# A change to a kernel

A Trainium2 kernel in Tile for eight cores. Each change is traced through the code before it is run; then its result is given, and at the end why.

## The inputs

From the reference program:

~~~python
kernel_name = 'mk_seq_preln_d1_jaxref_r8_e00280'
~~~

The reference program's inputs, by name, type and shape, before any split over the cores:

~~~text
L0_attn_x: bfloat16 [4, 1024, 128]
L0_attn_w_qkv: bfloat16 [128, 384]
L0_attn_b_qkv: bfloat16 [384]
L0_attn_w_out: bfloat16 [128, 128]
L0_attn_b_out: bfloat16 [128]
L0_attn_w1_rpe: bfloat16 [1, 32]
L0_attn_b1_rpe: bfloat16 [32]
L0_attn_w2_rpe: bfloat16 [32, 16]
L0_attn_b2_rpe: bfloat16 [16]
L0_ffn_router_w: bfloat16 [8, 128]
L0_ffn_w_gate: bfloat16 [8, 128, 256]
L0_ffn_w_up: bfloat16 [8, 128, 256]
L0_ffn_w_down: bfloat16 [8, 256, 128]
~~~

## The kernel

This version passes the check below.

~~~python
import contextlib
import numpy as np
import concourse.bass as bass
from concourse import mybir
F32 = mybir.dt.float32
BF16 = mybir.dt.bfloat16
U32 = mybir.dt.uint32
ACT = mybir.ActivationFunctionType
ALU = mybir.AluOpType
ET = mybir.EngineType
H = 16
LMAX = float(np.log1p(1023.0))
POOL_UNITS = (0, 10, 12)
POOL_AV = (3, 13, 15)
TR = 896
NW = 640
def input_shard_spec():
    return {}
def _bf16(a):
    import ml_dtypes
    return np.asarray(a, np.float32).astype(ml_dtypes.bfloat16)
def _consts(nc):
    def grp(off):
        r = np.concatenate([np.arange(NW) + off, np.arange(NW) + 512 + off]).astype(np.float32)
        rel = (np.sign(r) * np.log1p(np.abs(r))).astype(np.float32)
        return np.repeat(rel.reshape(2, 1, NW), 32, axis=1).reshape(64, NW)
    r = np.arange(2048, dtype=np.float32) - 1023
    rels = (np.sign(r) * np.log1p(np.abs(r))).astype(np.float32).reshape(1, 2048)
    relc = np.concatenate([grp(-511), grp(-1023), grp(1)], axis=0)
    hm = np.zeros((128, 16), np.float32)
    for h in range(H):
        hm[8 * h : 8 * h + 8, h] = 1.0 / np.sqrt(8.0)
    pack = np.concatenate(
        [np.eye(128, dtype=np.float32), hm, np.tile(np.arange(8, dtype=np.float32), (128, 1))], axis=1
    )
    z = np.zeros((128, 128))
    return (
        nc.inline_tensor(np.ascontiguousarray(relc), name="relc"),
        nc.inline_tensor(np.ascontiguousarray(pack), name="cpack"),
        nc.inline_tensor(rels, name="rels"),
        nc.inline_tensor(_bf16(np.concatenate([np.eye(128), np.eye(128)[::-1], z, np.eye(128), z], axis=1)), name="identb"),
    )
def _rep(ap, n):
    return bass.AP(ap.tensor, ap.offset, [[0, n]] + [list(d) for d in ap.ap])
def kernel(tc, ins, outs):
    nc = tc.nc
    out = outs[0]
    x = ins["L0_attn_x"]
    xf = x.rearrange("b t c -> (b t) c")
    relc_d, cpack_d, rels_d, identb_d = _consts(nc)
    fr_d = nc.dram_tensor("fr", [16, 2048], F32)
    eg_d = [nc.dram_tensor("eg0", [32, NW], BF16), nc.dram_tensor("eg1", [32, NW], BF16)]
    with contextlib.ExitStack() as es:
        cst = es.enter_context(tc.tile_pool(name="cst", bufs=1))
        wk = es.enter_context(tc.tile_pool(name="wk", bufs=3))
        pp = es.enter_context(tc.tile_pool(name="pp", bufs=20))
        pq = es.enter_context(tc.tile_pool(name="pq", bufs=6))
        ps = es.enter_context(tc.tile_pool(name="ps", bufs=3, space=bass.MemoryType.PSUM))
        pm = es.enter_context(tc.tile_pool(name="pm", bufs=1, space=bass.MemoryType.PSUM))
        po = es.enter_context(tc.tile_pool(name="po", bufs=1, space=bass.MemoryType.PSUM))
        es.enter_context(tc.manual_schedule(engines={ET.DVE, ET.Pool, ET.SP}))
        def psS(dtype=F32):
            return ps.tile([128, 1024 if dtype == F32 else 2048], dtype, tag="S", name="S")
        def psM(dtype=F32):
            return pm.tile([128, 512 if dtype == F32 else 1024], dtype, tag="M", name="M")
        def ct(shape, dtype, name):
            return cst.tile(shape, dtype, name=name)
        relo = ct([64, NW], F32, "relo")
        relt = ct([128, NW], F32, "relt")
        xt = ct([128, 8, 128], BF16, "xt")
        pid = nc.sync.partition_id()
        half = pid % 2
        t0 = pid * 512
        t1 = (pid // 2) * 1024 + (512 - half * 512)
        nc.sync.dma_start(out=xt[:, 0, :], in_=xf[bass.ds(t0, 128), :])
        nc.sync.dma_start(
            out=xt[:, 1:4, :], in_=xf[bass.ds(t0 + 128, 384), :].rearrange("(n p) c -> p n c", p=128)
        )
        nc.sync.dma_start(
            out=xt[:, 4:8, :], in_=xf[bass.ds(t1, 512), :].rearrange("(n p) c -> p n c", p=128)
        )
        nc.sync.dma_start(out=relt[64:128, :], in_=relc_d[bass.ds(half * 64 + 64, 64), :])
        wout = ct([128, 128], BF16, "wout")
        bout = ct([1, 128], BF16, "bout")
        rwb = ct([128, 8], BF16, "rwb")
        nc.sync.dma_start(out=wout[:], in_=ins["L0_attn_w_out"][:, :])
        nc.sync.dma_start(out=bout[:], in_=ins["L0_attn_b_out"].rearrange("(o c) -> o c", o=1))
        nc.sync.dma_start(out=rwb[:], in_=ins["L0_ffn_router_w"].rearrange("e d -> d e"))
        w1c = ct([128, 1], BF16, "w1c")
        b1c = ct([128, 1], BF16, "b1c")
        w2c = ct([128, 16], BF16, "w2c")
        b2c = ct([32, 1], BF16, "b2c")
        wqkv = ct([128, 384], BF16, "wqkv")
        identbj = ct([128, 640], BF16, "identb_s")
        bqk = ct([128, 3], BF16, "bqk")
        nc.scalar.dma_start(out=relo[:], in_=relc_d[0:64, :])
        nc.scalar.dma_start(out=w1c[:], in_=_rep(ins["L0_attn_w1_rpe"].rearrange("o h -> h o"), 4))
        nc.scalar.dma_start(out=b1c[:], in_=_rep(ins["L0_attn_b1_rpe"].rearrange("(h o) -> h o", o=1), 4))
        warm = ct([1, 2], F32, "warm")
        warm2 = ct([1, 2], F32, "warm2")
        nc.vector.memset(warm[:], 0.5)
        nc.scalar.activation(out=warm2[:], in_=warm[:], func=ACT.Exp)
        nc.scalar.dma_start(out=wqkv[:], in_=ins["L0_attn_w_qkv"][:, :])
        nc.scalar.dma_start(out=bqk[:], in_=ins["L0_attn_b_qkv"].rearrange("(k p) -> p k", p=128))
        identb = identbj[:, 0:128]
        identj = identbj[:, 128:256]
        nc.gpsimd.dma_start(out=identbj[:, 0:256], in_=identb_d[:, 0:256])
        nc.gpsimd.dma_start(out=w2c[:], in_=_rep(ins["L0_attn_w2_rpe"][:, :], 4))
        nc.gpsimd.dma_start(out=b2c[:], in_=_rep(ins["L0_attn_b2_rpe"].rearrange("(h o) -> h o", o=1), 2))
        nhalf = ct([128, 8], F32, "nhalf")
        nc.vector.memset(nhalf[:], -0.5)
        inve = ct([128, 2], F32, "inve")
        nc.vector.memset(inve[:], float(np.exp(-1.0)))
        ones1 = ct([1, 128], BF16, "ones1")
        nc.vector.memset(ones1[:], 1.0)
        w2b = ct([128, 2, 16], F32, "w2b")
        nc.vector.memset(w2b[:], 0.0)
        vaug = ct([128, 8, H, 9], BF16, "vaug")
        nc.vector.memset(vaug[:], 1.0)
        w1f = ct([128, 1], F32, "w1f")
        b1f = ct([128, 1], F32, "b1f")
        b2f = ct([32, 1], F32, "b2f")
        w2h = ct([128, 2, 16], BF16, "w2h")
        cpack = ct([128, 152], F32, "cpack_s")
        nc.gpsimd.dma_start(out=cpack[:], in_=cpack_d[:, :])
        warmp = ct([1, 2], F32, "warmp")
        nc.gpsimd.tensor_tensor(out=warmp[:], in0=warm[:], in1=warm[:], op=ALU.pow)
        identf = cpack[:, 0:128]
        hmask = cpack[:, 128:144]
        iota8 = cpack[:, 144:152]
        nc.vector.tensor_copy(out=w1f[:], in_=w1c[:])
        nc.vector.tensor_copy(out=b1f[:], in_=b1c[:])
        def rpe_weights():
            for c in range(4):
                s = slice(32 * c, 32 * c + 32)
                nc.vector.tensor_copy(out=w2b[s, c % 2, :], in_=w2c[s, :])
            nc.vector.tensor_copy(out=b2f[:], in_=b2c[:])
            nc.gpsimd.tensor_copy(out=w2h[:], in_=w2b[:])
        hid = ct([128, NW], F32, "hid")
        egs = [ct([32, NW], BF16, "egs0"), ct([32, NW], BF16, "egs1")]
        tab = [ct([128, H, TR], BF16, "tab0"), ct([128, H, TR], BF16, "tab1")]
        def bias_hid(reg, rel):
            s = slice(64 * reg, 64 * reg + 64)
            nc.scalar.activation(out=hid[s, :], in_=rel, func=ACT.Relu, scale=w1f[s, :], bias=b1f[s, :])
        def bias_mm0(f, a, b):
            for c in range(a, b):
                nc.tensor.matmul(
                    out=f[0:32, 128 * c : 128 * c + 128],
                    lhsT=w2b[0:64].rearrange("p a b -> p (a b)"),
                    rhs=hid[0:64, 128 * c : 128 * c + 128],
                    start=True,
                    stop=True,
                )
        hhi = ct([128, NW], BF16, "hhi")
        hlo = ct([128, NW], BF16, "hlo")
        def bias_split():
            s = slice(64, 128)
            nc.gpsimd.tensor_copy(out=hhi[s, :], in_=hid[s, :])
            nc.gpsimd.tensor_tensor(out=hlo[s, :], in0=hid[s, :], in1=hhi[s, :], op=ALU.subtract)
        def bias_mm_split(a, b):
            s = slice(64, 128)
            f = psM()
            for i, hh in enumerate((hhi, hlo)):
                nc.tensor.matmul(
                    out=f[0:32, 0 : b - a],
                    lhsT=w2h[s].rearrange("p a b -> p (a b)"),
                    rhs=hh[s, a:b],
                    start=(i == 0),
                    stop=(i == 1),
                )
            return f
        def bias_exp(reg, f, a=0, b=NW):
            nc.scalar.activation(out=egs[reg][:, a:b], in_=f[0:32, 0 : b - a], func=ACT.Exp, bias=b2f[:])
        def bias_out(reg):
            (nc.sync, nc.scalar)[reg].dma_start(out=eg_d[reg][:, :], in_=egs[reg][:])
        def table(reg, c0, c1, h0=0, h1=H):
            g = c0 // 512
            src = eg_d[reg][16 * g + h0 : 16 * g + h1, c0 - 512 * g : c1 - 512 * g]
            src = bass.AP(src.tensor, src.offset, [[1, 128]] + [list(d) for d in src.ap])
            nc.sync.dma_start(out=tab[reg][:, h0:h1, c0:c1], in_=src)
        st = ct([128, 8, 6], F32, "st")
        mv = ct([128, 8, 2], F32, "mv")
        ve = ct([128, 8], F32, "ve")
        rstd = ct([128, 8], F32, "rstd")
        xn = ct([128, 8, 128], BF16, "xn")
        xnT = ct([128, 1024], BF16, "xnT")
        def ln_bn(n):
            nc.vector.bn_stats(out=st[:, n, :], in_=xt[:, n, :])
            nc.vector.bn_aggr(out=mv[:, n, :], in_=st[:, n, :])
        def ln_rstd(a, b):
            nc.vector.tensor_scalar(
                out=ve[:, a:b], in0=mv[:, a:b, 1], scalar1=1e-5, scalar2=None, op0=ALU.add
            )
            nc.gpsimd.tensor_tensor(out=rstd[:, a:b], in0=ve[:, a:b], in1=nhalf[:, a:b], op=ALU.pow)
        def ln_apply(a, b):
            for n in range(a, b):
                nc.vector.tensor_scalar(
                    out=xn[:, n, :],
                    in0=xt[:, n, :],
                    scalar1=mv[:, n, 0:1],
                    scalar2=rstd[:, n : n + 1],
                    op0=ALU.subtract,
                    op1=ALU.mult,
                )
        def ln_transpose(a, b):
            tp = psM(BF16)
            for n in range(a, b):
                nc.tensor.transpose(out=tp[:, 128 * (n - a) : 128 * (n - a) + 128], in_=xn[:, n, :], identity=identj)
            return tp
        KT = ct([128, 1024], BF16, "KT")
        qT = ct([128, 512], BF16, "qT")
        qexp = ct([128, H, 4, 128], BF16, "qexp")
        bf = ct([128, 1], F32, "bf")
        gmask = ct([128, 32], F32, "gmask")
        def mm_k(ps_, a, b):
            nc.tensor.matmul(out=ps_, lhsT=wqkv[:, 128:256], rhs=xnT[:, 128 * a : 128 * b], start=True, stop=True)
        def mm_q(ps_, a, b):
            nc.tensor.matmul(out=ps_, lhsT=wqkv[:, 0:128], rhs=xnT[:, 128 * a : 128 * b], start=True, stop=True)
        def mm_v(ps_, a, b):
            for n in range(a, b):
                nc.tensor.matmul(
                    out=ps_[:, 128 * (n - a) : 128 * (n - a) + 128],
                    lhsT=xnT[:, 128 * n : 128 * n + 128],
                    rhs=wqkv[:, 256:384],
                    start=True,
                    stop=True,
                )
        def ev_q(ps_, a, b):
            n = b - a
            nc.scalar.activation(
                out=qT[:, 128 * a : 128 * b].rearrange("p (n c) -> p n c", n=n),
                in_=ps_.rearrange("p (n c) -> p n c", n=n)[:, :, ::-1],
                func=ACT.Identity,
                bias=bf[:],
            )
        def ev_v(ps_, a, b):
            nc.scalar.copy(
                out=vaug[:, a:b, :, 0:8].rearrange("p n h d -> p (n h) d"),
                in_=ps_.rearrange("p (m d) -> p m d", d=8),
            )
        def q_mask(h, a, b, eng=None):
            o_ = qexp[:, h, a:b, :].rearrange("p n c -> p (n c)")
            i_ = qT[:, 128 * a : 128 * b]
            if eng is nc.scalar:
                nc.scalar.activation(out=o_, in_=i_, func=ACT.Copy, scale=hmask[:, h : h + 1])
            else:
                (eng or nc.vector).tensor_scalar(
                    out=o_, in0=i_, scalar1=hmask[:, h : h + 1], scalar2=None, op0=ALU.mult
                )
        O_tiles = {}
        gens = []
        pend_mul, pend_av, pend_pool = [], [], []
        def kb_of(kp_, k):
            return (3, 7)[kp_ // 2] - 2 * (kp_ % 2) - k
        def unit_qk(qt, kp_, k, o):
            S = psS()
            kb = kb_of(kp_, k)
            for i in range(2):
                nc.tensor.matmul(
                    out=S[:, 512 * i : 512 * i + 512],
                    lhsT=KT[:, 128 * kb : 128 * kb + 128],
                    rhs=qexp[:, 8 * o + 4 * i : 8 * o + 4 * i + 4, qt, :],
                    start=True,
                    stop=True,
                )
            return S
        def unit_exp(qt, kp_, k, o, S):
            P = pp.tile([128, 8, 128], BF16, tag="P", name="P")
            nc.scalar.activation(out=P[:], in_=S[:], func=ACT.Exp)
            pend_mul.append(((qt, kp_, k, o), P))
        def do_mul(pool=False):
            key, P = pend_mul.pop(-1 if pool else 0)
            qt, kp_, k, o = key
            c0 = 128 * (qt + 2 * (kp_ % 2) + k)
            (nc.gpsimd if pool else nc.vector).tensor_tensor(
                out=P[:], in0=P[:], in1=tab[kp_ // 2][:, 8 * o : 8 * o + 8, c0 : c0 + 128], op=ALU.mult
            )
            (pend_pool if pool else pend_av).append((key, P))
        av_count = {}
        def do_av(pend=None):
            (qt, kp_, k, o), P2 = (pend or pend_av).pop(0)
            if qt not in O_tiles:
                O_tiles[qt] = po.tile([128, H, 9], F32, tag="O", name="O")
                av_count[qt] = 0
            O = O_tiles[qt]
            for hh in range(8):
                h = 8 * o + hh
                nc.tensor.matmul(
                    out=O[:, h, :],
                    lhsT=P2[:, hh, :],
                    rhs=vaug[:, kb_of(kp_, k), h, :],
                    start=(av_count[qt] == 0 and hh == 0),
                    stop=(av_count[qt] >= 14),
                    skip_group_check=True,
                )
            av_count[qt] += 1
            if av_count[qt] == 16:
                gens.append(head(qt))
        x2s = ct([128, 4, 128], F32, "x2s")
        x2h = ct([128, 4, 2, 128], BF16, "x2h")
        xTb = ct([128, 4, 128], BF16, "xTb")
        xg = ct([128, 8, 4, 128], BF16, "xg")
        def head(qt):
            O = O_tiles.pop(qt)
            on = wk.tile([128, H, 8], BF16, name="on")
            norm(O, on[:])
            yield from head_rest(qt, on[:].rearrange("p h d -> p (h d)"), xt[:, qt, :])
        def norm(O, on):
            rec = wk.tile([128, H], F32, name="rec")
            nc.vector.reciprocal(out=rec[:], in_=O[:, :, 8])
            nc.vector.tensor_tensor(
                out=on,
                in0=O[:, :, 0:8],
                in1=rec[:].rearrange("p (h o) -> p h o", o=1).to_broadcast([128, H, 8]),
                op=ALU.mult,
            )
        def head_rest(qt, on, xres):
            t1 = psM(BF16)
            nc.tensor.transpose(out=t1[:, 0:128], in_=on, identity=identb)
            yield
            onT = wk.tile([128, 128], BF16, name="onT")
            if qt < 3:
                nc.vector.tensor_copy(out=onT[:], in_=t1[:, 0:128])
            else:
                nc.scalar.copy(out=onT[:], in_=t1[:, 0:128])
            yp = psM()
            nc.tensor.matmul(out=yp[:, 0:128], lhsT=onT[:], rhs=wout[:], start=True, stop=False)
            nc.tensor.matmul(out=yp[:, 0:128], lhsT=ones1[:], rhs=brow2[:, 0, :], start=False, stop=False)
            nc.tensor.matmul(out=yp[:, 0:128], lhsT=ones1[:], rhs=brow2[:, 1, :], start=False, stop=True)
            yield
            x2 = x2s[:, qt, :]
            nc.vector.tensor_tensor(out=x2, in0=yp[:, 0:128], in1=xres, op=ALU.add)
            st2 = wk.tile([128, 6], F32, name="st2")
            mv2 = wk.tile([128, 2], F32, name="mv2")
            nc.vector.bn_stats(out=st2[:], in_=x2)
            nc.vector.bn_aggr(out=mv2[:], in_=st2[:])
            rs2 = wk.tile([128, 1], F32, name="rs2")
            ve2 = wk.tile([128, 1], F32, name="ve2")
            nc.vector.tensor_scalar(out=ve2[:], in0=mv2[:, 1:2], scalar1=1e-5, scalar2=None, op0=ALU.add)
            nc.gpsimd.tensor_tensor(out=rs2[:], in0=ve2[:], in1=nhalf[:, 0:1], op=ALU.pow)
            yield
            xn2 = wk.tile([128, 128], F32, name="xn2")
            nc.vector.tensor_scalar(
                out=xn2[:], in0=x2, scalar1=mv2[:, 0:1], scalar2=rs2[:], op0=ALU.subtract, op1=ALU.mult
            )
            t2 = psM()
            nc.tensor.transpose(out=t2[:, 0:128], in_=xn2[:], identity=identf)
            yield
            xTf = wk.tile([128, 128], F32, name="xTf")
            if qt < 3:
                nc.vector.tensor_copy(out=xTf[:], in_=t2[:, 0:128])
            else:
                nc.scalar.copy(out=xTf[:], in_=t2[:, 0:128])
            nc.gpsimd.tensor_copy(out=xTb[:, qt, :], in_=xTf[:])
            lp = psM()
            nc.tensor.matmul(out=lp[:, 0:8], lhsT=xTf[:], rhs=rwf[:], start=True, stop=True)
            yield
            lg = wk.tile([128, 8], F32, name="lg")
            nc.vector.tensor_copy(out=lg[:], in_=lp[:, 0:8])
            mx = wk.tile([128, 8], F32, name="mx")
            ix = wk.tile([128, 8], U32, name="ix")
            nc.vector.max(out=mx[:], in_=lg[:])
            nc.vector.max_index(out=ix[:], in_max=mx[:], in_values=lg[:])
            ex = wk.tile([128, 2], F32, name="ex")
            nc.gpsimd.tensor_tensor(out=ex[:], in0=inve[:], in1=mx[:, 0:2], op=ALU.pow)
            ixf = wk.tile([128, 2], F32, name="ixf")
            nc.gpsimd.tensor_copy(out=ixf[:], in_=ix[:, 0:2])
            yield
            nc.gpsimd.tensor_copy(out=x2h[:, qt, 0, :], in_=x2)
            nc.gpsimd.tensor_tensor(out=x2h[:, qt, 1, :], in0=x2, in1=x2h[:, qt, 0, :], op=ALU.subtract)
            sg = wk.tile([128, 2], F32, name="sg")
            sm = wk.tile([128, 1], F32, name="sm")
            nc.vector.tensor_scalar(out=sg[:], in0=ex[:], scalar1=1.0, scalar2=None, op0=ALU.add)
            nc.vector.reciprocal(out=sg[:], in_=sg[:])
            nc.vector.scalar_tensor_tensor(
                out=sm[:], in0=sg[:, 0:1], scalar=1e-10, in1=sg[:, 1:2], op0=ALU.add, op1=ALU.add
            )
            nc.vector.reciprocal(out=sm[:], in_=sm[:])
            ve = nc.vector
            ve.tensor_scalar(out=sg[:], in0=sg[:], scalar1=sm[:], scalar2=None, op0=ALU.mult)
            e0 = wk.tile([128, 8], F32, name="e0")
            e1 = wk.tile([128, 8], F32, name="e1")
            ge = wk.tile([128, 8], BF16, name="ge")
            ve.tensor_scalar(
                out=e0[:], in0=iota8, scalar1=ixf[:, 0:1], scalar2=sg[:, 0:1], op0=ALU.is_equal, op1=ALU.mult
            )
            ve.tensor_scalar(
                out=e1[:], in0=iota8, scalar1=ixf[:, 1:2], scalar2=sg[:, 1:2], op0=ALU.is_equal, op1=ALU.mult
            )
            ve.tensor_tensor(out=ge[:], in0=e0[:], in1=e1[:], op=ALU.add)
            for half_ in range(2):
                gb = psM()
                for i in range(4):
                    e = 4 * half_ + i
                    nc.tensor.matmul(
                        out=gb[:, 128 * i : 128 * i + 128],
                        lhsT=ge[:, e : e + 1].to_broadcast([128, 128]),
                        rhs=identb,
                        start=True,
                        stop=True,
                    )
                yield
                nc.vector.tensor_tensor(
                    out=xg[:, 4 * half_ : 4 * half_ + 4, qt, :],
                    in0=gb[:].rearrange("p (e t) -> p e t", e=4),
                    in1=xTb[:, qt : qt + 1, :].to_broadcast([128, 4, 128]),
                    op=ALU.mult,
                )
        def pairs(ap, b):
            return ap.rearrange("p (m b) -> p b m", b=2)[:, b, :]
        def ffn(q0, q1, Y, yout):
            nt = q1 - q0
            w = 128 * nt
            steps = [(e, k) for e in range(8) for k in range(2)]
            per = 1 if nt > 2 else 4 // nt
            groups = [(q, min(2, q1 - q)) for q in range(q0, q1, 2)]
            cnt = [0]
            def acc(lhs, rhs, g, n, last):
                for b in range(n):
                    nc.tensor.matmul(
                        out=Y[:, 256 * g + 128 * b : 256 * g + 128 * b + 128],
                        lhsT=pairs(lhs, b) if n == 2 else lhs,
                        rhs=rhs,
                        start=(cnt[0] == 0),
                        stop=last,
                        skip_group_check=True,
                    )
                    cnt[0] += 1
            for g, (q, n) in enumerate(groups):
                for j in range(n):
                    sel = identb if n == 1 else identbj[:, (384, 256)[j] : (384, 256)[j] + 256]
                    for hl in range(2):
                        acc(sel, x2h[:, q + j, hl, :], g, n, False)
            for i in range(0, 16, per):
                gu = psS()
                for m in range(2):
                    for jj in range(per):
                        e, k = steps[i + jj]
                        rhs = xTb[:, q0:q1, :] if m == 0 else xg[:, e, q0:q1, :]
                        nc.tensor.matmul(
                            out=gu[:, 512 * m + w * jj : 512 * m + w * jj + w],
                            lhsT=(wg, wu)[m][:, e, 128 * k : 128 * k + 128],
                            rhs=rhs.rearrange("p n t -> p (n t)"),
                            start=True,
                            stop=True,
                        )
                th = pq.tile([128, 512], BF16, tag="th", name="th")
                nc.scalar.activation(out=th[:, 0 : w * per], in_=gu[:, 0 : w * per], func=ACT.Silu)
                u = gu[:, 512 : 512 + w * per]
                if per == 1 and i % 2 == 1:
                    uc = pq.tile([128, 512], BF16, tag="uc", name="uc")
                    nc.scalar.copy(out=uc[:, 0 : w * per], in_=u)
                    u = uc[:, 0 : w * per]
                hT = pq.tile([128, 512], BF16, tag="hT", name="hT")
                nc.vector.tensor_tensor(out=hT[:, 0 : w * per], in0=th[:, 0 : w * per], in1=u, op=ALU.mult)
                if i % 2 == 1 or i in (0, 8):
                    step()
                for jj in range(per):
                    e, k = steps[i + jj]
                    for g, (q, n) in enumerate(groups):
                        c = w * jj + 256 * g
                        acc(hT[:, c : c + 128 * n], wd[:, e, k, :], g, n, i + jj == 15)
            for g, (q, n) in enumerate(groups):
                nc.vector.tensor_copy(out=yout[g], in_=Y[:, 256 * g : 256 * g + 128 * n])
        flag = ct([1, 1], U32, "flag")
        safe = ct([128, 4], F32, "safe")
        def guard():
            G = psM()
            for i in range(2):
                nc.gpsimd.tensor_copy(out=gmask[:, 16 * i : 16 * i + 16], in_=hmask)
            for i in range(2):
                w = wqkv[:, 128 * i : 128 * i + 128]
                nc.tensor.matmul(out=G[:, 128 * i : 128 * i + 128], lhsT=w, rhs=w, start=True, stop=True)
            hx = wk.tile([32, 2], F32, name="hx")
            aw2 = wk.tile([32, 16], F32, name="aw2")
            b2a = wk.tile([16, 1], F32, name="b2a")
            one = wk.tile([128, 1], F32, name="one")
            ba = wk.tile([128, 1], F32, name="ba")
            g_ = nc.gpsimd
            g_.memset(safe[:], 1.0)
            g_.memset(one[:], 1.0)
            def absv(out, in_):
                nc.vector.scalar_tensor_tensor(out=out, in0=in_, scalar=-1.0, in1=in_, op0=ALU.mult, op1=ALU.max)
            absv(hx[:, 0:1], w1f[0:32])
            absv(aw2[:], w2b[0:32, 0, :])
            absv(b2a[:], b2f[0:16])
            absv(ba[:], bf[:])
            g_.tensor_scalar(out=hx[:, 0:1], in0=hx[:, 0:1], scalar1=LMAX, scalar2=b1f[0:32], op0=ALU.mult, op1=ALU.add)
            g_.tensor_scalar(out=hx[:, 0:1], in0=hx[:, 0:1], scalar1=0.0, scalar2=None, op0=ALU.max)
            g_.tensor_scalar(out=safe[:, 3:4], in0=ba[:], scalar1=0.5, scalar2=None, op0=ALU.is_le)
            yield
            ga = wk.tile([128, 2, 128], F32, name="ga")
            nc.vector.tensor_tensor(
                out=ga[:].rearrange("p i (h d) -> p (i h) d", d=8),
                in0=G[:, 0:256].rearrange("p (m d) -> p m d", d=8),
                in1=gmask[:].rearrange("p (m o) -> p m o", o=1).to_broadcast([128, 32, 8]),
                op=ALU.mult,
            )
            yield
            gs = wk.tile([128, 2], F32, name="gs")
            nc.vector.tensor_reduce(
                out=gs[:], in_=ga[:], op=ALU.add, axis=mybir.AxisListType.X, apply_absolute_value=True
            )
            g_.tensor_scalar(out=safe[:, 0:2], in0=gs[:], scalar1=float(0.9 / np.sqrt(8.0)), scalar2=None, op0=ALU.is_le)
            F = psM()
            nc.tensor.matmul(out=F[0:16, 0:1], lhsT=aw2[:], rhs=hx[:, 0:1], start=True, stop=True)
            yield
            nc.vector.tensor_scalar(
                out=safe[0:16, 2:3], in0=F[0:16, 0:1], scalar1=b2a[:], scalar2=24.0, op0=ALU.add, op1=ALU.is_le
            )
            C = psM()
            nc.tensor.matmul(out=C[0:1, 0:4], lhsT=one[:], rhs=safe[:], start=True, stop=True)
            yield
            low = wk.tile([1, 4], F32, name="low")
            nc.vector.tensor_scalar(out=low[:], in0=C[0:1, 0:4], scalar1=127.5, scalar2=None, op0=ALU.is_lt)
            nc.vector.tensor_reduce(out=flag[:], in_=low[:], op=ALU.max, axis=mybir.AxisListType.X)
            yield
        def shifted():
            space = [(t[:].rearrange("p h c -> p (h c)")) for t in tab]
            used = [0, 0]
            def ct(shape, dtype, name):
                n = int(np.prod(shape[1:])) * (2 if dtype == F32 else 1)
                i = 0 if used[0] + n <= H * TR else 1
                ap = space[i][0 : shape[0], used[i] : used[i] + n]
                used[i] += n
                ap = ap.bitcast(F32) if dtype == F32 else ap
                return ap if len(shape) == 2 else ap.rearrange("p (a b) -> p a b", a=shape[1])
            relr = ct([32, 2048], F32, "relr")
            fr = ct([16, 2048], F32, "fr_s")
            nc.sync.dma_start(out=relr[:], in_=_rep(rels_d[0, :], 32))
            nc.scalar.activation(out=relr[:], in_=relr[:], func=ACT.Relu, scale=w1f[0:32, :], bias=b1f[0:32, :])
            for i in range(4):
                f = psM()
                c = slice(512 * i, 512 * i + 512)
                nc.tensor.matmul(out=f[0:16, :], lhsT=w2b[0:32, 0, :], rhs=relr[:, c], start=True, stop=True)
                nc.vector.tensor_scalar(out=fr[:, c], in0=f[0:16, :], scalar1=b2f[0:16], scalar2=None, op0=ALU.add)
            nc.sync.dma_start(out=fr_d[:, :], in_=fr[:])
            wf = ct([128, 384], F32, "wf")
            nc.vector.tensor_copy(out=wf[:], in_=wqkv[:])
            xr = ct([128, 1024], F32, "xr")
            kr = ct([128, 1024], F32, "kr")
            qf = ct([128, 1024], F32, "qf")
            xnf = ct([128, 128], F32, "xnf")
            tabh = ct([128, 1920], F32, "tabh")
            qh = ct([128, 128], F32, "qh")
            sb = ct([128, 1024], F32, "sb")
            mx = wk.tile([128, 8], F32, name="mxs")
            nmx = wk.tile([128, 1], F32, name="nmx")
            rc = wk.tile([128, 1], F32, name="rc")
            pb = ct([128, 1024], BF16, "pb")
            pT = ct([128, 1024], BF16, "pT")
            onall = ct([128, 8, 128], BF16, "onall")
            ong = ct([128, 4, 128], BF16, "ong")
            xres = ct([128, 4, 128], BF16, "xres")
            with tc.For_i(0, 4, 1) as b:
                nc.sync.dma_start(out=xt[:], in_=xf[bass.ds(b * 1024, 1024), :].rearrange("(n p) c -> p n c", p=128))
                for n in range(8):
                    ln_bn(n)
                ln_rstd(0, 8)
                for n in range(8):
                    nc.vector.tensor_scalar(
                        out=xnf[:],
                        in0=xt[:, n, :],
                        scalar1=mv[:, n, 0:1],
                        scalar2=rstd[:, n : n + 1],
                        op0=ALU.subtract,
                        op1=ALU.mult,
                    )
                    tp = psM()
                    nc.tensor.transpose(out=tp[:, 0:128], in_=xnf[:], identity=identf)
                    nc.vector.tensor_copy(out=xr[:, 128 * (7 - n) : 128 * (8 - n)], in_=tp[:, 0:128][:, ::-1])
                for i in range(2):
                    qk = psS()
                    for c in range(2):
                        nc.tensor.matmul(
                            out=qk[:, 512 * c : 512 * c + 512],
                            lhsT=wf[:, 128 * i : 128 * i + 128],
                            rhs=xr[:, 512 * c : 512 * c + 512],
                            start=True,
                            stop=True,
                        )
                    if i == 0:
                        nc.scalar.activation(out=qf[:], in_=qk[:][:, ::-1], func=ACT.Identity, bias=bf[:])
                    else:
                        nc.scalar.copy(out=kr[:], in_=qk[:])
                for n in range(8):
                    vp = psM()
                    nc.tensor.matmul(
                        out=vp[:, 0:128], lhsT=xr[:, 128 * n : 128 * n + 128], rhs=wf[:, 256:384], start=True, stop=True
                    )
                    ev_v(vp[:, 0:128], n, n + 1)
                for h in range(H):
                    src = fr_d[h : h + 1, :]
                    nc.sync.dma_start(out=tabh[:], in_=bass.AP(src.tensor, src.offset, [[1, 128], [1, 1920]]))
                    with tc.For_i(0, 8, 1) as qt:
                        nc.vector.tensor_scalar(
                            out=qh[:],
                            in0=qf[:, bass.ds(qt * 128, 128)],
                            scalar1=hmask[:, h : h + 1],
                            scalar2=None,
                            op0=ALU.mult,
                        )
                        S = psS()
                        for c in range(2):
                            c_ = slice(512 * c, 512 * c + 512)
                            nc.tensor.matmul(out=S[:, c_], lhsT=qh[:], rhs=kr[:, c_], start=True, stop=True)
                        nc.vector.tensor_tensor(
                            out=sb[:], in0=S[:], in1=tabh[:, bass.ds(qt * 128, 1024)], op=ALU.add
                        )
                        nc.vector.max(out=mx[:], in_=sb[:])
                        nc.vector.tensor_scalar(out=nmx[:], in0=mx[:, 0:1], scalar1=-1.0, scalar2=None, op0=ALU.mult)
                        nc.scalar.activation(out=pb[:], in_=sb[:], func=ACT.Exp, bias=nmx[:])
                        tp = psM(BF16)
                        for n in range(8):
                            c_ = slice(128 * n, 128 * n + 128)
                            nc.tensor.transpose(out=tp[:, c_], in_=pb[:, c_], identity=identb)
                        nc.vector.tensor_copy(out=pT[:], in_=tp[:])
                        O = po.tile([128, 16], F32, tag="O", name="Os")
                        for n in range(8):
                            nc.tensor.matmul(
                                out=O[:, 0:9],
                                lhsT=pT[:, 128 * n : 128 * n + 128],
                                rhs=vaug[:, n, h, :],
                                start=(n == 0),
                                stop=(n == 7),
                            )
                        nc.vector.reciprocal(out=rc[:], in_=O[:, 8:9])
                        nc.vector.tensor_scalar(
                            out=onall[:, bass.ds(qt, 1), 8 * h : 8 * h + 8].rearrange("p a d -> p (a d)"),
                            in0=O[:, 0:8],
                            scalar1=rc[:],
                            scalar2=None,
                            op0=ALU.mult,
                        )
                with tc.For_i(0, 2, 1) as g:
                    row = b * 1024 + g * 512
                    nc.sync.dma_start(
                        out=xres[:], in_=xf[bass.ds(row, 512), :].rearrange("(n p) c -> p n c", p=128)
                    )
                    nc.vector.tensor_copy(out=ong[:], in_=onall[:, bass.ds(g * 4, 4), :])
                    for qt in range(4):
                        for _ in head_rest(qt, ong[:, qt, :], xres[:, qt, :]):
                            pass
                    Y = po.tile([128, 512], F32, tag="O", name="Y")
                    ffn(0, 3, Y, [y01[:], y2[:]])
                    Y3 = psM()
                    ffn(3, 4, Y3, [y3[:]])
                    o1 = out.rearrange("b t c -> (b t) c")
                    nc.sync.dma_start(
                        out=o1[bass.ds(row, 256), :].rearrange("(t k) c -> t (k c)", k=2), in_=y01[:]
                    )
                    nc.sync.dma_start(out=o1[bass.ds(row + 256, 128), :], in_=y2[:])
                    nc.sync.dma_start(out=o1[bass.ds(row + 384, 128), :], in_=y3[:])
        with tc.manual_schedule(engines={ET.PE}):
            bias_hid(0, relo[:])
            ln_bn(0)
            ln_rstd(0, 1)
            rpe_weights()
            f0 = psS()
            ln_apply(0, 1)
            tpa = ln_transpose(0, 1)
            ln_bn(1)
            nc.vector.tensor_copy(out=xnT[:, 0:128], in_=tpa[:, 0:128])
            qa = psM()
            mm_q(qa[:, 0:128], 0, 1)
            mm_k(qa[:, 128:256], 0, 1)
            mm_v(qa[:, 256:384], 0, 1)
            bias_mm0(f0, 0, 5)
            nc.gpsimd.tensor_copy(out=bf[:], in_=bqk[:, 0:1])
            ln_bn(2)
            ln_bn(3)
            ln_rstd(1, 4)
            ev_q(qa[:, 0:128], 0, 1)
            nc.scalar.copy(out=KT[:, 0:128], in_=qa[:, 128:256])
            bias_hid(1, relt[64:128, :])
            bias_split()
            for h in range(8):
                q_mask(h, 0, 1, nc.scalar if h >= 5 else None)
            ev_v(qa[:, 256:384], 0, 1)
            bias_exp(0, f0)
            bias_out(0)
            table(0, 256, 512, 0, 8)
            table(0, 0, 256, 0, 8)
            table(0, 256, 512, 8, 16)
            table(0, 0, 256, 8, 16)
        u_order = [(0, 1, 1, 0), (0, 1, 1, 1), (0, 1, 0, 0), (0, 1, 0, 1)]
        u_order += [(0, 0, k, o) for k in (1, 0) for o in range(2)]
        for qt in range(4):
            for kp_ in range(4):
                for o in range(2):
                    for k in (0, 1):
                        if (qt, kp_, k, o) not in u_order:
                            u_order.append((qt, kp_, k, o))
        wg = ct([128, 8, 256], BF16, "wg")
        wu = ct([128, 8, 256], BF16, "wu")
        wd = ct([128, 8, 2, 128], BF16, "wd")
        brow = ct([1, 128], F32, "brow")
        brow2 = ct([1, 2, 128], BF16, "brow2")
        rwf = ct([128, 8], F32, "rwf")
        def prologue_rest():
            for h in range(8, 16):
                q_mask(h, 0, 1, nc.scalar if h >= 14 else None)
            ln_apply(1, 4)
            tpb = ln_transpose(1, 4)
            ln_bn(4)
            nc.vector.tensor_copy(out=xnT[:, 128:512], in_=tpb[:, 0:384])
            kb_ = psM()
            mm_k(kb_[:, 0:384], 1, 4)
            ln_bn(5)
            nc.vector.tensor_copy(out=KT[:, 128:512], in_=kb_[:, 0:384])
            yield
            f1 = bias_mm_split(0, 512)
            bias_exp(1, f1, 0, 512)
            f2 = bias_mm_split(512, NW)
            bias_exp(1, f2, 512, NW)
            bias_out(1)
            ln_bn(6)
            ln_bn(7)
            ln_rstd(4, 8)
            yield
            vb = psM()
            mm_v(vb[:, 0:384], 1, 4)
            ev_v(vb[:, 0:384], 1, 4)
            ln_apply(4, 8)
            yield
            tpc = ln_transpose(4, 8)
            nc.vector.tensor_copy(out=xnT[:, 512:1024], in_=tpc[:, 0:512])
            kc = psM()
            mm_k(kc[:], 4, 8)
            nc.vector.tensor_copy(out=KT[:, 512:1024], in_=kc[:])
            yield
            qb = psM()
            mm_q(qb[:, 0:384], 1, 4)
            ev_q(qb[:, 0:384], 1, 4)
            for h in range(16):
                q_mask(h, 1, 2, nc.gpsimd if h < 10 else None)
            yield
            vc = psM()
            mm_v(vc[:], 4, 8)
            ev_v(vc[:], 4, 8)
            table(1, 0, 256)
            table(1, 256, 512)
            for r in range(2):
                table(r, 512, 640)
            nc.sync.dma_start(out=identbj[:, 256:640], in_=identb_d[:, 256:640])
            nc.sync.dma_start(out=wg[:], in_=ins["L0_ffn_w_gate"].rearrange("e d h -> d e h"))
            nc.sync.dma_start(out=wu[:], in_=ins["L0_ffn_w_up"].rearrange("e d h -> d e h"))
            nc.sync.dma_start(out=wd[:], in_=ins["L0_ffn_w_down"].rearrange("e (k p) d -> p e k d", p=128))
            for r in range(2):
                table(r, 640, 768)
            for r in range(2):
                table(r, 768, 896)
            yield
            yield
            br = psM()
            nc.tensor.matmul(out=br[0:1, 0:128], lhsT=bqk[:, 2:3], rhs=wout[:], start=True, stop=False)
            nc.tensor.matmul(out=br[0:1, 0:128], lhsT=ones1[:, 0:1], rhs=bout[:], start=False, stop=True)
            nc.vector.tensor_copy(out=brow[:], in_=br[0:1, 0:128])
            nc.vector.tensor_copy(out=brow2[:, 0, :], in_=brow[:])
            nc.vector.tensor_tensor(out=brow2[:, 1, :], in0=brow[:], in1=brow2[:, 0, :], op=ALU.subtract)
            nc.vector.tensor_copy(out=rwf[:], in_=rwb[:])
            yield
            yield from guard()
            for h in range(0, 16, 2):
                q_mask(h, 2, 4, nc.gpsimd)
                yield
                q_mask(h + 1, 2, 4)
        y01 = ct([128, 256], BF16, "y01")
        y2 = ct([128, 128], BF16, "y2")
        y3 = ct([128, 128], BF16, "y3")
        def step():
            for g_ in list(gens):
                if next(g_, 1):
                    gens.remove(g_)
        N = len(u_order)
        pro = prologue_rest()
        S_q = {0: unit_qk(*u_order[0])}
        acto = contextlib.ExitStack()
        for n in range(N):
            if n == 16:
                acto.enter_context(tc.manual_schedule(engines={ET.Activation, ET.PE}))
            next(pro, None)
            unit_exp(*u_order[n], S_q.pop(n))
            for m in (n + 1, n + 2):
                if m < N and m not in S_q and (m == n + 1 or n >= 16):
                    S_q[m] = unit_qk(*u_order[m])
            if n >= 16 and n % 16 in POOL_UNITS:
                do_mul(True)
            if pend_pool and n % 16 in POOL_AV:
                do_av(pend_pool)
            if n >= 4:
                for i in range(2):
                    if len(pend_mul) > 1:
                        do_mul()
                        if len(pend_av) > 1:
                            do_av()
            step()
        while pend_mul:
            do_mul()
        while pend_av:
            do_av()
        step()
        acto.close()
        e01 = ct([128, 8, 256], BF16, "e01")
        e2 = ct([128, 8, 128], BF16, "e2")
        e3 = ct([128, 8, 128], BF16, "e3")
        of = out.rearrange("b t c -> (b t c)")
        op = of.rearrange("(r t c) -> t r c", r=8, c=256)
        of = of.rearrange("(r t c) -> t r c", r=8, c=128)
        Y = po.tile([128, 512], F32, tag="O", name="Y")
        ffn(0, 3, Y, [y01[:], y2[:]])
        with tc.collective(replica_groups=[list(range(8))], shared_outs=[e01[:], e2[:], e3[:]], sems=3) as cc:
            pat = "R p f -> S p R f"
            inc = cc.remote_dma_broadcast_einops(e01[:], y01[:], remote_sem=cc.sems[0], repeat=pat)
            cc.remote_dma_broadcast_einops(e2[:], y2[:], remote_sem=cc.sems[1], repeat=pat)
            Y3 = psM()
            ffn(3, 4, Y3, [y3[:]])
            cc.wait_inc(cc.sems[0], inc, acquire=[e01[:]])
            nc.sync.dma_start(out=op[0:128], in_=e01[:])
            cc.wait_inc(cc.sems[1], inc, acquire=[e2[:]])
            cc.remote_dma_broadcast_einops(e3[:], y3[:], remote_sem=cc.sems[2], repeat=pat)
            nc.gpsimd.dma_start(out=of[256:384], in_=e2[:])
            cc.wait_inc(cc.sems[2], inc, acquire=[e3[:]])
        nc.sync.dma_start(out=of[384:512], in_=e3[:])
        fv = nc.values_load(flag[0:1, 0:1], min_val=0, max_val=1)
        with tc.If(fv > 0):
            shifted()
~~~

## The check

Each version is built for the chip and then run in the instruction-level simulator with its race detector on. The run must end, and the outputs must be finite and agree with the reference within bounds. A version can fail by a data race, a semaphore race, a deadlock, NaN or inf, wrong values, a read of memory that it has not written, or a refusal by the build. The simulator fills memory that was never written with NaN and refuses most reads of bytes that still belong to an earlier tile. Tile gives a tile its slot at its first write; tiles of one tag take their slots in the order in which the code first writes them, while other ready work may be reordered; a deadlock over slots is found when the kernel is built.

## Change 1, to the kernel above

~~~diff
--- before.py
+++ after.py
@@ -10,8 +10,8 @@
 ET = mybir.EngineType
 H = 16
 LMAX = float(np.log1p(1023.0))
-POOL_UNITS = (0, 10, 12)
-POOL_AV = (3, 13, 15)
+POOL_UNITS = (0, 3, 6, 9, 12)
+POOL_AV = (3, 6, 9, 12, 15)
 TR = 896
 NW = 640
 def input_shard_spec():
@@ -792,7 +792,7 @@
                 for i in range(2):
                     if len(pend_mul) > 1:
                         do_mul()
-                        if len(pend_av) > 1:
+                        if len(pend_av) > 2:
                             do_av()
             step()
         while pend_mul:
~~~

### Trace

1. The diff, in order.
 - Hunk 1: `POOL_UNITS` goes from (0, 10, 12) to (0, 3, 6, 9, 12), and `POOL_AV` from (3, 13, 15) to (3, 6, 9, 12, 15). This touches which `P` tiles (tag "P", 20 slots) are multiplied on `nc.gpsimd`, and at which trip they reach `do_av`, which writes the PSUM tile tag "O".
 - Hunk 2: the drain threshold goes from `len(pend_av) > 1` to `> 2`. One more `P` tile waits, and every ordinary `do_av` comes later. No shape, index or semaphore is written differently.

2. Operand legality. `do_mul(True)` runs `nc.gpsimd.tensor_tensor` on `P` and `tab`, both SBUF tiles. The Trainium skill's PSUM page bars GpSimd from PSUM only, and no PSUM operand appears here. The added Pool multiplies are the same instruction form as the existing ones, so legality holds.

3. PSUM slots. `ps` has 3 tiles of 4096 bytes, which is 6 banks. `pm` has 1 bank and `po`, with `bufs=1`, has 1 bank. The total is 8 of 8 banks. Tag "O" therefore has exactly one slot, shared by the O tiles of qt 0, 1, 2, 3 and later `Y`.

4. Units per qt. `u_order` starts with 8 units of qt 0, and the loops add the remainder: 4 kp × 2 o × 2 k = 16 per qt. Units 0-15 are qt 0, and unit 16 is the first of qt 1. `head(qt)` is appended only at `if av_count[qt] == 16`, and its `norm` holds the last reads of that O tile.

5. Question: does every qt 0 accumulation come before the first qt 1 accumulation? The new code, first trips:
 - n=0..3: no multiplies, pend_mul = [0,1,2,3].
 - n=4: multiplies 0 and 1; pend_av = [0,1], and 2 > 2 is false, so no AV.
 - n=5: multiply 2, AV 0; multiply 3, AV 1; pend_av = [2,3].
 - n=6: multiply 4, AV 2; multiply 5, AV 3; pend_mul = [6], pend_av = [4,5].
 - n=7: multiply 6, AV 4; pend_mul = [7], and the second pass stops at `len(pend_mul) > 1`.
 - From here each trip does one multiply (unit n-1) and one AV (unit n-3).

6. Recheck of n=6 and the steady rate: after n=7, pend_av = [5,6] and AVs 0-4 are done. At n=15, unit 14 is multiplied and AV 12 is done. The state is pend_mul = [15], pend_av = [13,14], with 13 AVs of qt 0 issued.

7. The boundary, new code:
 - n=16: 16 % 16 = 0 is a pool unit. `pend_mul.pop(-1)` takes 16, so pend_pool = [16]. pend_mul = [15], so no ordinary multiply.
 - n=17: multiply 15, pend_av = [13,14,15], AV 13.
 - n=18: multiply 17, pend_av = [14,15,17], AV 14. The qt 0 count is 15.
 - n=19: residue 3 is now a pool unit, so 19 joins pend_pool = [16,19]. Residue 3 is also in `POOL_AV`, so `do_av(pend_pool)` takes unit 16, of qt 1. Unit 15 is still in pend_av = [15,17].
 - n=20: multiply 18, pend_av = [15,17,18], AV 15. Only now does the count reach 16 and `head(0)` start.

8. The passing version at the same place: with threshold 1, n=15 ends with pend_av = [14]. n=17 does AV 14, and n=18 multiplies 17 and does AV 15, so `head(0)` is appended and `norm` is issued in `step()` at n=18. Unit 16 follows at n=19. The old margin was one trip, and the new threshold removes it.

9. Consequence. At n=19 `if qt not in O_tiles` holds for qt 1, so `po.tile([128, H, 9], F32, tag="O", name="O")` is called, and its eight matmuls are its first write. The single slot still belongs to O of qt 0, released only after AV 15 and `norm`. From n=16, `acto.enter_context(tc.manual_schedule(engines={ET.Activation, ET.PE}))` keeps PE in code order, so unit 16's matmuls stand ahead of AV 15's. The first waits for the slot; the release waits for AV 15; AV 15 stands behind the first on PE. The cycle is closed.

10. Remaining places. Tag "P" has only a few live entries against 20 slots. `while pend_av` drains leftovers at the end. pend_pool at n=63 is emptied by five AV trips against five pool units per qt. None of these is met earlier.

11. Weighing. The cycle over the one "O" slot follows from Python list order and PE order alone, so it is certain on every schedule, and it should be found when the kernel is built. The forecast is a deadlock.

Verdict before the run: it deadlocks (chance of passing: 3 in 100).

### Result

The version deadlocked.

~~~text
concourse.bass_interp.DeadlockException: Deadlock detected!
Tile O_654 (needed by I-655, InstMatmult from kernel.py::288) is waiting for a slot of tag 'O' (without tag= or offset=, a tile's tag is its name) of pool 'po' (bufs=1); all of that tag's slots are held by O_390.
If the tiles on a line above must be live at the same time, raise bufs= for their tag or give some of them another tag.
Core 0, ins I-656, InstMatmult from kernel.py::288 deadlocked waiting for instruction I-655, InstMatmult from kernel.py::288 to start in instruction I-656
Core 0, ins I-657, InstMatmult from kernel.py::288 deadlocked waiting for instruction I-655, InstMatmult from kernel.py::288 to start in instruction I-657
Core 0, ins I-659, InstMatmult from kernel.py::288 deadlocked waiting for instruction I-657, InstMatmult from kernels/tile_own_d
~~~

## Trying a fix

Steps 7 and 9 found this. The message agrees: the one slot of tag 'O' in pool 'po' (bufs=1) is held by O_390, likely qt 0's tile, while I-655, the matmul from line 288, waits to write O_654, likely qt 1's. Residue 3 in `POOL_AV` is at fault.

~~~diff
--- before.py
+++ after.py
@@ -12,5 +12,5 @@
 LMAX = float(np.log1p(1023.0))
 POOL_UNITS = (0, 3, 6, 9, 12)
-POOL_AV = (3, 6, 9, 12, 15)
+POOL_AV = (6, 9, 12, 14, 15)
 TR = 896
 NW = 640
~~~

AV 15 and `norm` come at n=20, the first qt 1 matmuls at n=21 with unit 17, and pool unit 16 at n=22. Each later boundary repeats this 16 trips on. Residues 6, 9, 12, 14, 15 take pool units 0, 3, 6, 9, 12, so `pend_pool` empties by n=63. The guard's PSUM tiles end before `head(0)`, and P tiles stay far below 20. A hidden second fault is a small risk. Chance of passing: 93 in 100.

The patched version passed the check.

By the code, AV 15 and `norm` at n=20 now precede the first qt 1 matmuls, unit 17 at n=21 and unit 16 at n=22; the run shows that the deadlock is gone. It was not run on a chip. The patch cures the fault for the check and keeps the Pool units and `> 2`. It gives up the early turn of pooled AVs: unit 16 moves from n=19 to n=22. Putting `> 1` back would bring AV 15 to n=18; no run tested that alone.

## Why change 1 failed

The deciding rule is in the code and in the rule for slots that the check states: `po` has `bufs=1`, so the next group's first write must not stand in PE's order ahead of the last accumulation of the group that holds the slot, because `norm`, whose reads on the Vector engine must end before the slot is released, waits for that accumulation. Residue 3 stood in the passing kernel too. What protected it there was the threshold `> 1`, which put unit 15 at n=18, one trip before unit 16.

On a chip. The build stops while the instructions are being ordered, so no program exists and nothing reaches a chip.

The trace in hindsight. The forecast was right. Steps 7 and 9 decided it, and both hold. The patched version bears this out: it keeps the threshold `> 2` and the five Pool units, changes only the residues in `POOL_AV`, and passes. No step rested on left-out lines, and no second fault showed.

To carry over. When a queue threshold, or the trips at which a side queue is drained, changes before a one-slot accumulator, replay by hand the trips where one group's last accumulation meets the next group's first, including side queues that issue ahead of the main loop.
